# A change to a kernel

A Trainium2 kernel in Tile for eight cores. Each change is traced through the code before it is run; then its result is given, and at the end why.

## The inputs

From the reference program:

~~~python
kernel_name = 'mk_flamingo_gated_d1_seqx_r4_421739'
~~~

The reference program's inputs, by name, type and shape, before any split over the cores:

~~~text
x: bfloat16 [2, 1024, 256]
ctx_1024: bfloat16 [2, 77, 256]
fside_BxS2_0: bfloat16 [2, 77]
g_xattn: bfloat16 [1]
g_ffn: bfloat16 [1]
L0_xattn_Wq: bfloat16 [256, 1024]
L0_xattn_Wk: bfloat16 [256, 1024]
L0_xattn_Wv: bfloat16 [256, 1024]
L0_xattn_Wo: bfloat16 [1024, 256]
L0_ffn_wr: bfloat16 [256, 8]
L0_ffn_br: bfloat16 [8]
L0_ffn_w1: bfloat16 [8, 256, 1024]
L0_ffn_b1: bfloat16 [8, 1024]
L0_ffn_w2: bfloat16 [8, 1024, 256]
L0_ffn_b2: bfloat16 [8, 256]
~~~

## The kernel

This version passes the check below.

~~~python
import concourse.bass as bass
from concourse import mybir
from concourse.libnrt import CoreAddress, get_dma_mask_from_physical
from concourse.masks import make_identity
from concourse.replica_groups import logical_to_physical_core_id
F32 = mybir.dt.float32
BF = mybir.dt.bfloat16
I32 = mybir.dt.int32
F16 = mybir.dt.float16
U32 = mybir.dt.uint32
ALU = mybir.AluOpType
ACT = mybir.ActivationFunctionType
AX = mybir.AxisListType
EPS = 1e-5
def input_shard_spec():
    return {
        "x": ("core_a", ("core_b", "hbm"), None),
        "ctx_1024": ("core_a", None, None),
        "fside_BxS2_0": ("core_a", None),
    }
def kernel(tc, ins, outs):
    nc = tc.nc
    x = ins["x"][0]
    ctx = ins["ctx_1024"][0]
    S = 77
    with tc.sbuf_pool(name="sb", bufs=1) as sb, tc.psum_pool(name="ps", bufs=8) as ps, tc.manual_schedule():
        uid = [0]
        def T(shape, dt, name):
            return sb.tile(shape, dt, name=name)
        zz = T([128, 256], BF, "zz")
        def PB(dt=F32, warm=0):
            uid[0] += 1
            p = ps.tile([128, 512 if dt == F32 else 1024], dt, name=f"ps{uid[0]}", tag="ps")
            o = p[:].bitcast(F32) if dt == BF else p[:]
            for _ in range(warm):
                nc.tensor.matmul(o[:, 0:256], lhsT=zz[:, 0:128], rhs=zz[:], start=True, stop=True)
            return p
        def fill(n):
            PB(F32, n)
        xb = T([128, 2, 256], BF, "xb")
        cb = T([S, 256], BF, "cb")
        Wq = T([128, 2, 1024], BF, "Wq")
        Wk = T([128, 2, 1024], BF, "Wk")
        Wv = T([128, 2, 1024], BF, "Wv")
        Wo = T([128, 8, 256], BF, "Wo")
        W1 = T([128, 8, 2, 1024], BF, "W1")
        W2 = [T([128, 8, 4, 256], BF, f"W2{h}") for h in range(2)]
        ind = T([S, 1], BF, "ind")
        wr = T([128, 2, 8], BF, "wr")
        br = T([128, 8], BF, "br")
        b1 = T([8, 1024], BF, "b1")
        b2 = T([8, 256], BF, "b2")
        gx = T([128, 2], BF, "gx")
        xv = x.rearrange("(t p) f -> p t f", p=128)
        nc.sync.dma_start(out=xb[:, 0], in_=xv[:, 0])
        nc.scalar.dma_start(out=xb[:, 1], in_=xv[:, 1])
        nc.sync.dma_start(out=cb[:], in_=ctx)
        wkv = ins["L0_xattn_Wk"].rearrange("(k p) f -> p k f", p=128)
        wqv = ins["L0_xattn_Wq"].rearrange("(k p) f -> p k f", p=128)
        for a in range(2):
            nc.sync.dma_start(out=Wk[:, :, a * 512:a * 512 + 512], in_=wkv[:, :, a * 512:a * 512 + 512])
            (nc.sync if a else nc.scalar).dma_start(out=Wq[:, :, a * 512:a * 512 + 512], in_=wqv[:, :, a * 512:a * 512 + 512])
        nc.sync.dma_start(out=Wv[:], in_=ins["L0_xattn_Wv"].rearrange("(k p) f -> p k f", p=128))
        nc.scalar.preload_act_table(ACT.Exp)
        nc.sync.dma_start(out=ind[:], in_=ins["fside_BxS2_0"][0].rearrange("(p o) -> p o", o=1))
        nc.sync.dma_start(out=wr[:], in_=ins["L0_ffn_wr"].rearrange("(k p) e -> p k e", p=128))
        nc.sync.dma_start(out=br[:], in_=ins["L0_ffn_br"][None, :].to_broadcast([128, 8]))
        nc.sync.dma_start(out=gx[:, 0:1], in_=ins["g_xattn"][None, :].to_broadcast([128, 1]))
        nc.sync.dma_start(out=gx[:, 1:2], in_=ins["g_ffn"][None, :].to_broadcast([128, 1]))
        nc.sync.dma_start(out=Wo[:], in_=ins["L0_xattn_Wo"].rearrange("(j p) f -> p j f", p=128))
        nc.sync.dma_start(out=b1[:], in_=ins["L0_ffn_b1"][:, :])
        nc.sync.dma_start(out=b2[:], in_=ins["L0_ffn_b2"][:, :])
        for e in range(8):
            nc.sync.dma_start(out=W1[:, e], in_=ins["L0_ffn_w1"][e].rearrange("(k p) f -> p k f", p=128))
        for h in range(2):
            for e in range(8):
                nc.sync.dma_start(out=W2[h][:, e], in_=ins["L0_ffn_w2"][e, h * 512:(h + 1) * 512, :].rearrange("(k p) h -> p k h", p=128))
        nc.vector.memset(zz[:], 0.0)
        ident = T([128, 128], BF, "ident")
        make_identity(nc, ident[:])
        mhalf = T([128, 2], F32, "mhalf")
        nc.vector.memset(mhalf[:], -0.5)
        nmx = [T([128, 128], BF, f"nmx{i}") for i in range(2)]
        for t in nmx:
            nc.vector.memset(t[:], 0.0)
        vb = [T([S, 8, 65], BF, f"vb{n}") for n in range(2)]
        for t in vb:
            nc.vector.memset(t[:, :, 64:65], 1.0)
        ones = T([128, 128], BF, "ones")
        nc.vector.memset(ones[:], 1.0)
        sel = T([128, 8, S], BF, "sel")
        nc.vector.memset(sel[:], 0.0)
        E8 = T([8, 512], BF, "E8")
        nc.vector.memset(E8[:], 0.0)
        mv1 = [T([128, 2], F32, f"mv1{i}") for i in range(2)]
        st1 = [T([128, 6], F32, f"st1{i}") for i in range(2)]
        rs1 = [T([128, 1], F32, f"rs1{i}") for i in range(2)]
        ve1 = [T([128, 1], F32, f"ve1{i}") for i in range(2)]
        for i in range(2):
            nc.vector.bn_stats(out=st1[i][:], in_=xb[:, i])
            nc.vector.bn_aggr(out=mv1[i][:], in_=st1[i][:])
            nc.vector.tensor_scalar(out=ve1[i][:], in0=mv1[i][:, 1:2], scalar1=EPS, scalar2=None, op0=ALU.add)
            nc.gpsimd.tensor_tensor(out=rs1[i][:], in0=ve1[i][:], in1=mhalf[:, 0:1], op=ALU.pow)
        for s in range(2):
            v = sel[64 * s:64 * s + 64]
            nc.gpsimd.affine_select(out=v, in_=v, pattern=[[-1, 8], [0, S]], compare_op=ALU.not_equal, fill=1.0, base=0, channel_multiplier=1)
        triU = T([128, 128], BF, "triU")
        nc.gpsimd.memset(triU[:], 1.0)
        nc.gpsimd.affine_select(out=triU[:], in_=triU[:], pattern=[[1, 128]], compare_op=ALU.is_gt, fill=0.0, base=0, channel_multiplier=-1)
        iota = T([128, 8, 64], F16, "iota")
        nc.gpsimd.iota(iota[:], [[256, 8], [1, 64]], base=0, channel_multiplier=0, allow_small_or_imprecise_dtypes=True)
        iota8 = T([128, 8], F32, "iota8")
        nc.gpsimd.iota(iota8[:], [[1, 8]], base=0, channel_multiplier=0, allow_small_or_imprecise_dtypes=True)
        base = T([128, 2, 8], BF, "base")
        nc.gpsimd.iota(base[:], [[0, 2], [2, 8]], base=0, channel_multiplier=0, allow_small_or_imprecise_dtypes=True)
        e8v = E8[:].rearrange("p (e c) -> p e c", e=8)
        nc.gpsimd.affine_select(out=e8v, in_=e8v, pattern=[[-1, 8], [0, 64]], compare_op=ALU.not_equal, fill=1.0, base=0, channel_multiplier=1)
        iotaO = T([128, 2, 64], F16, "iotaO")
        nc.gpsimd.iota(iotaO[:], [[0, 2], [1, 64]], base=64, channel_multiplier=0, allow_small_or_imprecise_dtypes=True)
        pieces = [(i, h) for i in range(2) for h in range(2)]
        every = [T([64, 7, 256], BF, f"every{i}{h}") for i, h in pieces]
        identf = T([128, 128], F32, "identf")
        wrf = T([128, 2, 8], F32, "wrf")
        nc.gpsimd.tensor_copy(out=identf[:], in_=ident[:])
        nc.gpsimd.tensor_copy(out=wrf[:], in_=wr[:])
        for t in every[0:2]:
            nc.gpsimd.memset(t[:], 0.0)
        xn = [T([128, 256], BF, f"xn{i}") for i in range(2)]
        xnT = [T([128, 2, 128], BF, f"xnT{i}") for i in range(2)]
        cT = T([128, 2, S], BF, "cT")
        qT = {(i, a): T([128, 4, 128], BF, f"qT{i}{a}") for i in range(2) for a in range(2)}
        kT = [T([128, 4, S], BF, f"kT{b}") for b in range(2)]
        indf = T([S, 1], F32, "indf")
        tg = T([128, 2], F32, "tg")
        pc = PB(BF, 14)
        for k in range(2):
            nc.tensor.transpose(pc[:, k * 80:k * 80 + S], cb[:, k * 128:(k + 1) * 128], ident[0:S, 0:S])
        nc.scalar.copy(out=cT[:], in_=pc[:, 0:160].rearrange("p (k s) -> p k s", k=2)[:, :, 0:S])
        def ln1(i):
            nc.vector.tensor_scalar(out=xn[i][:], in0=xb[:, i], scalar1=mv1[i][:, 0:1], scalar2=rs1[i][:], op0=ALU.subtract, op1=ALU.mult)
            px = PB(BF)
            for k in range(2):
                nc.tensor.transpose(px[:, k * 128:k * 128 + 128], xn[i][:, k * 128:(k + 1) * 128], ident[:])
            nc.vector.tensor_copy(out=xnT[i][:], in_=px[:, 0:256].rearrange("p (k t) -> p k t", k=2))
        def kproj(b):
            p = PB()
            for j in range(4):
                for k in range(2):
                    nc.tensor.matmul(p[:, j * S:j * S + S], lhsT=Wk[:, k, (4 * b + j) * 128:(4 * b + j + 1) * 128], rhs=cT[:, k, :], start=(k == 0), stop=(k == 1))
            nc.scalar.copy(out=kT[b][:].rearrange("p j s -> p (j s)"), in_=p[:, 0:4 * S])
        def qproj(i, a):
            p = PB()
            for j in range(4):
                for k in range(2):
                    nc.tensor.matmul(p[:, j * 128:j * 128 + 128], lhsT=Wq[:, k, (4 * a + j) * 128:(4 * a + j + 1) * 128], rhs=xnT[i][:, k, :], start=(k == 0), stop=(k == 1))
            nc.scalar.copy(out=qT[i, a][:].rearrange("p j t -> p (j t)"), in_=p[:])
        pV = {}
        def vproj(n):
            pV[n] = PB()
            for k in range(2):
                nc.tensor.matmul(pV[n][0:S], lhsT=cT[:, k, :], rhs=Wv[:, k, n * 512:(n + 1) * 512], start=(k == 0), stop=(k == 1))
        def vout(n):
            nc.vector.tensor_scalar(out=vb[n][:, :, 0:64], in0=pV[n][0:S].rearrange("p (h d) -> p h d", d=64), scalar1=indf[:], scalar2=None, op0=ALU.mult)
        def q_of(i, a, jj, s):
            return qT[i, a][64 * s:64 * s + 64, jj, :]
        def k_of(a, jj, s):
            return kT[a][64 * s:64 * s + 64, jj, :]
        nmT = [T([128, 128], BF, f"nmT{i}") for i in range(2)]
        def rowmax(i, a, w=0):
            p = [PB(), PB(F32, w)]
            for jj in range(4):
                for s in range(2):
                    nc.tensor.matmul(p[s][:, jj * S:jj * S + S], lhsT=q_of(i, a, jj, s), rhs=k_of(a, jj, s), start=True, stop=True)
            for s in range(2):
                nc.vector.tensor_reduce(out=nmx[i][:, 64 * s + 4 * a:64 * s + 4 * a + 4], in_=p[s][:, 0:4 * S].rearrange("p (j s) -> p j s", s=S), axis=AX.X, op=ALU.max, negate=True)
        def nmt(i, w=0):
            pt = PB(BF, w)
            nc.tensor.transpose(pt[:, 0:128], nmx[i][:], ident[:])
            nc.scalar.copy(out=nmT[i][:], in_=pt[:, 0:128])
        pT = {(i, a, s): T([S, 4, 128], BF, f"pT{i}{a}{s}") for i in range(2) for a in range(2) for s in range(2)}
        psc = {}
        def score(i, a, w=0):
            psc[i, a] = p = [PB(), PB(F32, w)]
            for jj in range(4):
                for s in range(2):
                    nc.tensor.matmul(p[s][0:S, jj * 128:jj * 128 + 128], lhsT=k_of(a, jj, s), rhs=q_of(i, a, jj, s), start=(jj == 0), stop=False)
        def expo(i, a):
            p = psc[i, a]
            for jj in range(4):
                for s in range(2):
                    r = slice(64 * s, 64 * s + 64)
                    nc.tensor.matmul(p[s][0:S, jj * 128:jj * 128 + 128], lhsT=sel[r, 4 * a + jj, :], rhs=nmT[i][r, :], start=False, stop=(jj == 3))
            for s in range(2):
                nc.scalar.activation(pT[i, a, s][:].rearrange("p j t -> p (j t)"), p[s][0:S], ACT.Exp, scale=0.125)
        cx = {(i, a): T([128, 4, 2, 64], BF, f"cx{i}{a}") for i in range(2) for a in range(2)}
        rc = {(i, a, s): T([128, 4], F32, f"rc{i}{a}{s}") for i in range(2) for a in range(2) for s in range(2)}
        cxT = {(i, a): T([128, 4, 128], BF, f"cxT{i}{a}") for i in range(2) for a in range(2)}
        x2 = [T([128, 256], F32, f"x2{i}") for i in range(2)]
        def pv(i, a):
            p = [PB(), PB()]
            for s in range(2):
                for jj in range(4):
                    nc.tensor.matmul(p[s][:, jj * 65:jj * 65 + 65], lhsT=pT[i, a, s][:, jj, :], rhs=vb[a][:, 2 * jj + s, :], start=True, stop=True)
            v = [p[s][:, 0:260].rearrange("p (h d) -> p h d", d=65) for s in range(2)]
            for s in range(2):
                nc.vector.reciprocal(out=rc[i, a, s][:], in_=v[s][:, :, 64])
            for s in range(2):
                nc.vector.tensor_tensor(out=cx[i, a][:, :, s, :], in0=v[s][:, :, 0:64], in1=rc[i, a, s][:, :, None].to_broadcast([128, 4, 64]), op=ALU.mult)
        def cxt(i, a, copy):
            pt = PB(BF)
            for j in range(4):
                nc.tensor.transpose(pt[:, j * 128:(j + 1) * 128], cx[i, a][:, j].rearrange("p s d -> p (s d)"), ident[:])
            copy(out=cxT[i, a][:].rearrange("p j t -> p (j t)"), in_=pt[:, 0:512])
        def pair(shape, dt, name):
            return [T(shape, dt, f"{name}{i}") for i in range(2)]
        mv, st, rs, ve = pair([128, 2], F32, "mv"), pair([128, 6], F32, "st"), pair([128, 1], F32, "rs"), pair([128, 1], F32, "ve")
        nmr, tsc, sc, m8 = pair([128, 1], F32, "nmr"), pair([128, 8], F32, "tsc"), pair([128, 8], F32, "sc"), pair([128, 8], F32, "m8")
        i8, oh, jk, code = pair([128, 8], U32, "i8"), pair([128, 8], BF, "oh"), pair([128, 8], F32, "jk"), pair([128, 1], F32, "code")
        xh, xl, xn2, P = pair([128, 256], BF, "xh"), pair([128, 256], BF, "xl"), pair([128, 256], BF, "xn2_"), pair([128, 512], BF, "P")
        x2T = pair([128, 2, 128], F32, "x2T")
        cs = T([128, 8], F32, "cs")
        pw, pu, pc2 = {}, {}, {}
        ohT = T([8, 256], BF, "ohT")
        b2g = T([8, 256], BF, "b2g")
        def wo(i, a):
            if a == 0:
                pw[i] = PB()
            for j in range(4):
                nc.tensor.matmul(pw[i][:, 0:256], lhsT=cxT[i, a][:, j], rhs=Wo[:, 4 * a + j, :], start=(a == 0 and j == 0), stop=(a == 1 and j == 3))
        def wo_out(i):
            nc.vector.scalar_tensor_tensor(out=x2[i][:], in0=pw[i][:, 0:256], scalar=tg[:, 0:1], in1=xb[:, i], op0=ALU.mult, op1=ALU.add)
        def ln2(i, step):
            if step == 0:
                nc.vector.bn_stats(out=st[i][:], in_=x2[i][:])
            elif step == 1:
                nc.vector.bn_aggr(out=mv[i][:], in_=st[i][:])
            else:
                nc.vector.tensor_scalar(out=ve[i][:], in0=mv[i][:, 1:2], scalar1=EPS, scalar2=None, op0=ALU.add)
                nc.gpsimd.tensor_tensor(out=rs[i][:], in0=ve[i][:], in1=mhalf[:, 0:1], op=ALU.pow)
        def route_t(i):
            pt = PB()
            for k in range(2):
                nc.tensor.transpose(pt[:, k * 128:(k + 1) * 128], x2[i][:, k * 128:(k + 1) * 128], identf[:])
            nc.scalar.copy(out=x2T[i][:].rearrange("p k t -> p (k t)"), in_=pt[:, 0:256])
        def route_u(i):
            pu[i] = u = PB()
            for k in range(2):
                nc.tensor.matmul(u[:, 0:8], lhsT=x2T[i][:, k], rhs=wrf[:, k, :], start=(k == 0), stop=(k == 1))
        def aff(i, step):
            if step == 0:
                nc.vector.tensor_scalar(out=nmr[i][:], in0=mv[i][:, 0:1], scalar1=rs[i][:], scalar2=-1.0, op0=ALU.mult, op1=ALU.mult)
                nc.gpsimd.tensor_scalar(out=xn2[i][:], in0=x2[i][:], scalar1=rs[i][:], scalar2=nmr[i][:], op0=ALU.mult, op1=ALU.add)
            else:
                nc.vector.scalar_tensor_tensor(out=tsc[i][:], in0=cs[:], scalar=nmr[i][:], in1=br[:], op0=ALU.mult, op1=ALU.add)
        def pick(i, step):
            if step == 0:
                nc.vector.scalar_tensor_tensor(out=sc[i][:], in0=pu[i][:, 0:8], scalar=rs[i][:], in1=tsc[i][:], op0=ALU.mult, op1=ALU.add)
            elif step == 1:
                nc.vector.max(out=m8[i][:], in_=sc[i][:])
            elif step == 2:
                nc.vector.max_index(out=i8[i][:], in_max=m8[i][:], in_values=sc[i][:])
            else:
                nc.vector.tensor_scalar(out=oh[i][:], in0=iota8[:], scalar1=i8[i][:, 0:1], scalar2=None, op0=ALU.is_equal)
        def route_c(i):
            pc2[i] = c = PB()
            nc.tensor.matmul(c[:, 0:8], lhsT=ones[:], rhs=base[:, 0], start=True, stop=False)
            if i:
                nc.tensor.matmul(c[:, 0:8], lhsT=ones[:], rhs=oh[0][:], start=False, stop=False)
            nc.tensor.matmul(c[:, 0:8], lhsT=triU[:], rhs=oh[i][:], start=False, stop=True)
        def slot(i, step):
            if step == 0:
                nc.vector.scalar_tensor_tensor(out=jk[i][:], in0=pc2[i][:, 0:8], scalar=1.0, in1=oh[i][:], op0=ALU.mult, op1=ALU.mult, accum_out=code[i][:])
            else:
                nc.vector.tensor_scalar(out=P[i][:], in0=iota[:].rearrange("p e c -> p (e c)"), scalar1=code[i][:], scalar2=None, op0=ALU.is_equal)
        PT = pair([128, 4, 128], BF, "PT")
        def slot_t(i):
            pt = PB(BF)
            for g in range(4):
                nc.tensor.transpose(pt[:, g * 128:g * 128 + 128], P[i][:, g * 128:(g + 1) * 128], ident[:])
            nc.scalar.copy(out=PT[i][:].rearrange("p g t -> p (g t)"), in_=pt[:, 0:512])
        po = {}
        def residual_t():
            pt = PB(BF)
            for i in range(2):
                nc.tensor.transpose(pt[0:8, i * 128:(i + 1) * 128], oh[i][:], ident[:])
            nc.scalar.copy(out=ohT[:], in_=pt[0:8, 0:256])
        def residual(i, step):
            if step == 0:
                po[i] = PB()
                nc.tensor.matmul(po[i][:, 0:256], lhsT=ident[:], rhs=xh[i][:], start=True, stop=False)
            elif step == 1:
                nc.tensor.matmul(po[i][:, 0:256], lhsT=ident[:], rhs=xl[i][:], start=False, stop=False)
            else:
                nc.tensor.matmul(po[i][:, 0:256], lhsT=ohT[:, i * 128:(i + 1) * 128], rhs=b2g[:], start=False, stop=False)
        fill(2)
        ln1(0)
        fill(1)
        kproj(0)
        qproj(0, 0)
        ln1(1)
        kproj(1)
        qproj(0, 1)
        rowmax(0, 0)
        qproj(1, 0)
        rowmax(0, 1)
        qproj(1, 1)
        nc.scalar.copy(out=indf[:], in_=ind[:])
        nc.scalar.activation(tg[:], gx[:], ACT.Tanh)
        rowmax(1, 0)
        score(0, 0)
        nmt(0)
        rowmax(1, 1)
        expo(0, 0)
        score(0, 1)
        vproj(0)
        nmt(1)
        expo(0, 1)
        score(1, 0)
        vout(0)
        expo(1, 0)
        pv(0, 0)
        vproj(1)
        vout(1)
        score(1, 1)
        expo(1, 1)
        pv(0, 1)
        cxt(0, 0, nc.scalar.copy)
        pv(1, 0)
        cxt(0, 1, nc.scalar.copy)
        wo(0, 0)
        pv(1, 1)
        wo(0, 1)
        cxt(1, 0, nc.scalar.copy)
        wo_out(0)
        pcs = PB()
        for k in range(2):
            nc.tensor.matmul(pcs[:, 0:8], lhsT=ones[:], rhs=wr[:, k, :], start=(k == 0), stop=(k == 1))
        cxt(1, 1, nc.vector.tensor_copy)
        wo(1, 0)
        ln2(0, 0)
        nc.vector.tensor_copy(out=cs[:], in_=pcs[:, 0:8])
        ln2(0, 1)
        ln2(0, 2)
        route_t(0)
        wo(1, 1)
        wo_out(1)
        aff(0, 0)
        aff(0, 1)
        route_u(0)
        ln2(1, 0)
        pick(0, 0)
        ln2(1, 1)
        ln2(1, 2)
        pick(0, 1)
        pick(0, 2)
        pick(0, 3)
        fill(3)
        route_t(1)
        fill(2)
        route_u(1)
        route_c(0)
        aff(1, 0)
        slot(0, 0)
        aff(1, 1)
        pick(1, 0)
        slot(0, 1)
        pick(1, 1)
        pick(1, 2)
        pick(1, 3)
        nc.vector.tensor_scalar(out=b2g[:], in0=b2[:], scalar1=tg[0:8, 1:2], scalar2=None, op0=ALU.mult)
        for i in range(2):
            nc.gpsimd.tensor_copy(out=xh[i][:], in_=x2[i][:])
        for i in range(2):
            nc.gpsimd.tensor_tensor(out=xl[i][:], in0=x2[i][:], in1=xh[i][:], op=ALU.subtract)
        b1T = T([128, 8, 8], F32, "b1T")
        pb = PB(BF)
        for f in range(8):
            nc.tensor.transpose(pb[:, 8 * f:8 * f + 8], b1[:, f * 128:(f + 1) * 128], ident[0:8, 0:8])
        nc.scalar.copy(out=b1T[:].rearrange("p f e -> p (f e)"), in_=pb[:, 0:64])
        nc.scalar.preload_act_table(ACT.Gelu)
        fill(4)
        pg = [PB(), PB()]
        for k in range(2):
            nc.tensor.matmul(pg[k][:], lhsT=xn2[0][:, k * 128:(k + 1) * 128], rhs=P[0][:], start=True, stop=False)
        route_c(1)
        pn = PB()
        for i in range(2):
            nc.tensor.matmul(pn[:, 0:8], lhsT=ones[:], rhs=oh[i][:], start=(i == 0), stop=(i == 1))
        slot(1, 0)
        slot(1, 1)
        residual_t()
        slot_t(0)
        for i in range(2):
            residual(i, 0)
        xsT = [T([128, 512], BF, f"xsT{k}") for k in range(2)]
        for k in range(2):
            nc.tensor.matmul(pg[k][:], lhsT=xn2[1][:, k * 128:(k + 1) * 128], rhs=P[1][:], start=False, stop=True)
        nc.scalar.copy(out=xsT[0][:], in_=pg[0][:])
        nc.vector.tensor_copy(out=xsT[1][:], in_=pg[1][:])
        for step in (1, 2):
            for i in range(2):
                residual(i, step)
        slot_t(1)
        cm = T([128, 8], F32, "cm")
        ce = T([128, 8], U32, "ce")
        ef = T([128, 1], F32, "ef")
        oe = T([128, 8], F32, "oe")
        cA, PO = pair([128, 1], F32, "cA"), pair([128, 128], BF, "PO")
        bO = [T([128, 8, 8 >> n], F32, f"bO{n}") for n in range(4)]
        xsO = T([128, 2, 64], BF, "xsO")
        POT = T([128, 2, 128], BF, "POT")
        hO = T([128, 8, 64], BF, "hO")
        hpO = T([128, 8, 64], F32, "hpO")
        W1O = T([128, 2, 1024], BF, "W1O")
        W2O = [T([128, 4, 256], BF, f"W2O{h}") for h in range(2)]
        nc.vector.max(out=cm[:], in_=pn[:, 0:8])
        nc.vector.max_index(out=ce[:], in_max=cm[:], in_values=pn[:, 0:8])
        nc.gpsimd.tensor_copy(out=ef[:], in_=ce[:, 0:1])
        for i in range(2):
            nc.gpsimd.tensor_scalar(out=cA[i][:], in0=ef[:], scalar1=-256.0, scalar2=code[i][:], op0=ALU.mult, op1=ALU.add)
            nc.gpsimd.tensor_scalar(out=PO[i][:], in0=iotaO[:].rearrange("p s c -> p (s c)"), scalar1=cA[i][:], scalar2=None, op0=ALU.is_equal)
        nc.gpsimd.tensor_scalar(out=oe[:], in0=iota8[:], scalar1=ef[:], scalar2=None, op0=ALU.is_equal)
        nc.gpsimd.tensor_tensor(out=bO[0][:], in0=b1T[:], in1=oe[:, None, :].to_broadcast([128, 8, 8]), op=ALU.mult)
        for n in range(3):
            m = 4 >> n
            nc.gpsimd.tensor_tensor(out=bO[n + 1][:], in0=bO[n][:, :, 0:m], in1=bO[n][:, :, m:2 * m], op=ALU.add)
        def over_x():
            p = PB()
            for k in range(2):
                for i in range(2):
                    nc.tensor.matmul(p[:, 64 * k:64 * k + 64], lhsT=xn2[i][:, k * 128:(k + 1) * 128], rhs=PO[i][:, 0:64], start=(k == 0 and i == 0), stop=(k == 1 and i == 1))
            nc.scalar.copy(out=xsO[:].rearrange("p k c -> p (k c)"), in_=p[:, 0:128])
            pt = PB(BF)
            for i in range(2):
                nc.tensor.transpose(pt[:, 128 * i:128 * i + 128], PO[i][:], ident[:])
            nc.scalar.copy(out=POT[:].rearrange("p k c -> p (k c)"), in_=pt[:, 0:256])
        def over_w1():
            p = PB()
            for f in range(8):
                for k in range(2):
                    nc.tensor.matmul(p[:, 64 * f:64 * f + 64], lhsT=W1O[:, k, f * 128:(f + 1) * 128], rhs=xsO[:, k], start=(f == 0 and k == 0), stop=(f == 7 and k == 1))
            nc.vector.tensor_tensor(out=hpO[:], in0=p[:].rearrange("p (e c) -> p e c", e=8), in1=bO[3][:].to_broadcast([128, 8, 64]), op=ALU.add)
            nc.scalar.activation(hO[:], hpO[:], ACT.Gelu)
        def over_w2(k):
            for s in range(2):
                nc.tensor.matmul(pyO[64 * s:64 * s + 64, 0:256], lhsT=hO[:, 2 * k + s], rhs=W2O[k // 2][:, 2 * (k % 2) + s], start=(k == 0), stop=(k == 3))
        for t in every[2:4]:
            nc.gpsimd.memset(t[:], 0.0)
        hT = [T([128, 512], BF, f"hT{f}") for f in range(8)]
        hp = [T([128, 512], F32, f"hp{f}") for f in range(8)]
        for f in range(8):
            p = PB()
            for e in range(8):
                for k in range(2):
                    nc.tensor.matmul(p[:, 64 * e:64 * e + 64], lhsT=W1[:, e, k, f * 128:(f + 1) * 128], rhs=xsT[k][:, 64 * e:64 * e + 64], start=(e == 0 and k == 0), stop=(e == 7 and k == 1))
            nc.vector.tensor_tensor(out=hp[f][:].rearrange("p (e c) -> p e c", e=8), in0=p[:].rearrange("p (e c) -> p e c", e=8), in1=b1T[:, f, :, None].to_broadcast([128, 8, 64]), op=ALU.add)
            nc.scalar.activation(hT[f][:], hp[f][:], ACT.Gelu)
            if f == 3:
                over_x()
            if f == 3:
                ev = nc.vector.value_load(ce[0:1, 0:1], min_val=0, max_val=7)
                nc.vector.tensor_copy(out=W1O[:], in_=W1[:, bass.ds(ev, 1)].rearrange("p o k f -> p (o k) f"))
        over_w1()
        def over_copy(h):
            nc.vector.tensor_copy(out=W2O[h][:], in_=W2[h][:, bass.ds(ev, 1)].rearrange("p o k h -> p (o k) h"))
        over_copy(0)
        yb = [T([128, 256], BF, f"yb{g}") for g in range(4)]
        py = [PB() for g in range(4)]
        def w2(k, g):
            for s in range(2):
                nc.tensor.matmul(py[g][64 * s:64 * s + 64, 0:256], lhsT=hT[k][:, g * 128 + 64 * s:g * 128 + 64 * s + 64], rhs=W2[k // 4][:, 2 * g + s, k % 4], start=(k == 0), stop=(k == 7))
        pyO = PB()
        ybO = T([128, 256], BF, "ybO")
        fo = [T([128, 256], BF, f"fo{i}") for i in range(2)]
        def back(pt, y, last=False):
            for i in range(2):
                for s in range(2):
                    nc.tensor.matmul(po[i][64 * s:64 * s + 64, 0:256], lhsT=pt[i][:, 64 * s:64 * s + 64], rhs=y[:], start=False, stop=last)
        def slots(g):
            back([PT[i][:, g] for i in range(2)], yb[g], last=(g == 3))
        for k in range(4):
            for g in range(4):
                w2(k, g)
        for k in range(2):
            over_w2(k)
        for g in range(4):
            for k in range(4, 8):
                w2(k, g)
            if g % 2:
                nc.vector.tensor_scalar(out=yb[g][:], in0=py[g][:, 0:256], scalar1=tg[:, 1:2], scalar2=None, op0=ALU.mult)
            else:
                nc.scalar.activation(yb[g][:], py[g][:, 0:256], ACT.Copy, scale=tg[:, 1:2])
            if g:
                slots(g - 1)
            if g == 1:
                over_copy(1)
            if g == 2:
                for k in range(2, 4):
                    over_w2(k)
                nc.scalar.activation(ybO[:], pyO[:, 0:256], ACT.Copy, scale=tg[:, 1:2])
        back([POT[:, i] for i in range(2)], ybO)
        slots(3)
        nc.vector.tensor_copy(out=fo[0][:], in_=po[0][:, 0:256])
        nc.scalar.copy(out=fo[1][:], in_=po[1][:, 0:256])
        rows = outs[0][:, :, :].flatten_outer_dims()
        ov = rows.rearrange("(r t p) f -> p r t f", p=128, t=2)
        oh4 = rows.rearrange("(r t h p) f -> h p r t f", p=64, t=2, h=2)
        with tc.collective(replica_groups=[list(range(8))], shared_outs=[t[:] for t in every], sems=4) as cc:
            for arm in tc.SwitchCoreId([mybir.EngineType.Pool], n=128):
                rank = arm.logical % 8
                first = logical_to_physical_core_id(arm.logical - rank)
                if rank:
                    to = CoreAddress.from_physical(first)
                    mask = get_dma_mask_from_physical(arm.pa.phys, first)
                    for n, (i, h) in enumerate(pieces):
                        cc.remote_dma(every[n][:, rank - 1], fo[i][64 * h:64 * h + 64, :], remote_sem=cc.sems[n], pid=to.pnc, routing_id=to.rid, dma_engine_mask=mask)
                else:
                    total = sum(bin(get_dma_mask_from_physical(logical_to_physical_core_id(arm.logical + r), arm.pa.phys)).count("1") for r in range(1, 8))
                    cc.wait_entry_barrier(synchronizes=[t[:] for t in every])
                    for n in range(4):
                        cc.wait_inc(cc.sems[n], total, acquire=[every[n][:]])
        for i in range(2):
            nc.scalar.dma_start(out=ov[:, 0, i], in_=fo[i][:])
        for n, (i, h) in enumerate(pieces):
            nc.sync.dma_start(out=oh4[h, :, 1:8, i], in_=every[n][:])
~~~

## The check

Each version is built for the chip and then run in the instruction-level simulator with its race detector on. The run must end, and the outputs must be finite and agree with the reference within bounds. A version can fail by a data race, a semaphore race, a deadlock, NaN or inf, wrong values, a read of memory that it has not written, or a refusal by the build. The simulator fills memory that was never written with NaN and refuses most reads of bytes that still belong to an earlier tile. Tile gives a tile its slot at its first write; tiles of one tag take their slots in the order in which the code first writes them, while other ready work may be reordered; a deadlock over slots is found when the kernel is built.

## Change 1, to the kernel above

~~~diff
--- before.py
+++ after.py
@@ -119,6 +119,8 @@
         nc.gpsimd.iota(iotaO[:], [[0, 2], [1, 64]], base=64, channel_multiplier=0, allow_small_or_imprecise_dtypes=True)
         pieces = [(i, h) for i in range(2) for h in range(2)]
         every = [T([64, 7, 256], BF, f"every{i}{h}") for i, h in pieces]
+        thr = T([128, 3, 8], F32, "thr")
+        nc.gpsimd.iota(thr[:], [[64, 3], [0, 8]], base=64, channel_multiplier=0, allow_small_or_imprecise_dtypes=True)
         identf = T([128, 128], F32, "identf")
         wrf = T([128, 2, 8], F32, "wrf")
         nc.gpsimd.tensor_copy(out=identf[:], in_=ident[:])
@@ -336,13 +338,13 @@
         for k in range(2):
             nc.tensor.matmul(pcs[:, 0:8], lhsT=ones[:], rhs=wr[:, k, :], start=(k == 0), stop=(k == 1))
         cxt(1, 1, nc.vector.tensor_copy)
+        route_t(0)
         wo(1, 0)
+        wo(1, 1)
         ln2(0, 0)
         nc.vector.tensor_copy(out=cs[:], in_=pcs[:, 0:8])
         ln2(0, 1)
         ln2(0, 2)
-        route_t(0)
-        wo(1, 1)
         wo_out(1)
         aff(0, 0)
         aff(0, 1)
@@ -401,49 +403,86 @@
             for i in range(2):
                 residual(i, step)
         slot_t(1)
+        v24 = T([128, 3, 8], F32, "v24")
         cm = T([128, 8], F32, "cm")
         ce = T([128, 8], U32, "ce")
-        ef = T([128, 1], F32, "ef")
-        oe = T([128, 8], F32, "oe")
-        cA, PO = pair([128, 1], F32, "cA"), pair([128, 128], BF, "PO")
-        bO = [T([128, 8, 8 >> n], F32, f"bO{n}") for n in range(4)]
-        xsO = T([128, 2, 64], BF, "xsO")
-        POT = T([128, 2, 128], BF, "POT")
-        hO = T([128, 8, 64], BF, "hO")
-        hpO = T([128, 8, 64], F32, "hpO")
-        W1O = T([128, 2, 1024], BF, "W1O")
-        W2O = [T([128, 4, 256], BF, f"W2O{h}") for h in range(2)]
-        nc.vector.max(out=cm[:], in_=pn[:, 0:8])
-        nc.vector.max_index(out=ce[:], in_max=cm[:], in_values=pn[:, 0:8])
-        nc.gpsimd.tensor_copy(out=ef[:], in_=ce[:, 0:1])
-        for i in range(2):
-            nc.gpsimd.tensor_scalar(out=cA[i][:], in0=ef[:], scalar1=-256.0, scalar2=code[i][:], op0=ALU.mult, op1=ALU.add)
-            nc.gpsimd.tensor_scalar(out=PO[i][:], in0=iotaO[:].rearrange("p s c -> p (s c)"), scalar1=cA[i][:], scalar2=None, op0=ALU.is_equal)
-        nc.gpsimd.tensor_scalar(out=oe[:], in0=iota8[:], scalar1=ef[:], scalar2=None, op0=ALU.is_equal)
-        nc.gpsimd.tensor_tensor(out=bO[0][:], in0=b1T[:], in1=oe[:, None, :].to_broadcast([128, 8, 8]), op=ALU.mult)
-        for n in range(3):
-            m = 4 >> n
-            nc.gpsimd.tensor_tensor(out=bO[n + 1][:], in0=bO[n][:, :, 0:m], in1=bO[n][:, :, m:2 * m], op=ALU.add)
-        def over_x():
-            p = PB()
-            for k in range(2):
+        more = T([128, 1], I32, "more")
+        nc.vector.tensor_tensor(out=v24[:], in0=pn[:, None, 0:8].to_broadcast([128, 3, 8]), in1=thr[:], op=ALU.subtract)
+        nc.vector.max(out=cm[:], in_=v24[:].rearrange("p j e -> p (j e)"))
+        nc.vector.max_index(out=ce[:], in_max=cm[:], in_values=v24[:].rearrange("p j e -> p (j e)"))
+        class Block:
+            def __init__(self, n, bank=None):
+                self.n, self.bank = n, bank
+                self.ef, self.oe = T([128, 1], F32, f"ef{n}"), T([128, 8], F32, f"oe{n}")
+                self.c, self.P = pair([128, 1], F32, f"c{n}_"), pair([128, 128], BF, f"P{n}_")
+                self.b = [T([128, 8, 8 >> m], F32, f"b{n}{m}") for m in range(4)]
+                self.xs = T([128, 2, 64], BF, f"xs{n}")
+                self.PT = T([128, 2, 128], BF, f"PT{n}_")
+                self.h, self.hp = T([128, 8, 64], BF, f"h{n}"), T([128, 8, 64], F32, f"hp{n}")
+                self.W1 = T([128, 2, 1024], BF, f"W1{n}")
+                self.W2 = [T([128, 4, 256], BF, f"W2{n}{h}") for h in range(2)]
+                self.y = T([128, 256], BF, f"y{n}")
+            def find(self, eng):
+                eng.tensor_copy(out=self.ef[:], in_=ce[:, self.n:self.n + 1])
+                self.e = ce
+                sh = self.ef
+                if self.n:
+                    j, e, sh = (T([128, 1], F32, f"{v}{self.n}") for v in ("j", "e", "sh"))
+                    g = T([128, 1], F32, f"g{self.n}")
+                    self.e = T([128, 8], U32, f"eu{self.n}")
+                    eng.tensor_scalar(out=g[:], in0=self.ef[:], scalar1=8.0, scalar2=None, op0=ALU.is_ge)
+                    eng.tensor_scalar(out=j[:], in0=self.ef[:], scalar1=16.0, scalar2=g[:], op0=ALU.is_ge, op1=ALU.add)
+                    eng.tensor_scalar(out=g[:], in0=j[:], scalar1=-8.0, scalar2=self.ef[:], op0=ALU.mult, op1=ALU.add)
+                    eng.tensor_copy(out=self.ef[:], in_=g[:])
+                    eng.tensor_copy(out=self.e[:, self.n:self.n + 1], in_=g[:])
+                    eng.tensor_scalar(out=sh[:], in0=j[:], scalar1=0.25, scalar2=g[:], op0=ALU.mult, op1=ALU.add)
                 for i in range(2):
-                    nc.tensor.matmul(p[:, 64 * k:64 * k + 64], lhsT=xn2[i][:, k * 128:(k + 1) * 128], rhs=PO[i][:, 0:64], start=(k == 0 and i == 0), stop=(k == 1 and i == 1))
-            nc.scalar.copy(out=xsO[:].rearrange("p k c -> p (k c)"), in_=p[:, 0:128])
-            pt = PB(BF)
-            for i in range(2):
-                nc.tensor.transpose(pt[:, 128 * i:128 * i + 128], PO[i][:], ident[:])
-            nc.scalar.copy(out=POT[:].rearrange("p k c -> p (k c)"), in_=pt[:, 0:256])
-        def over_w1():
-            p = PB()
-            for f in range(8):
+                    eng.tensor_scalar(out=self.c[i][:], in0=sh[:], scalar1=-256.0, scalar2=code[i][:], op0=ALU.mult, op1=ALU.add)
+                    eng.tensor_scalar(out=self.P[i][:], in0=iotaO[:].rearrange("p s c -> p (s c)"), scalar1=self.c[i][:], scalar2=None, op0=ALU.is_equal)
+                eng.tensor_scalar(out=self.oe[:], in0=iota8[:], scalar1=self.ef[:], scalar2=None, op0=ALU.is_equal)
+                eng.tensor_tensor(out=self.b[0][:], in0=b1T[:], in1=self.oe[:, None, :].to_broadcast([128, 8, 8]), op=ALU.mult)
+                for n in range(3):
+                    m = 4 >> n
+                    eng.tensor_tensor(out=self.b[n + 1][:], in0=self.b[n][:, :, 0:m], in1=self.b[n][:, :, m:2 * m], op=ALU.add)
+            def psum(self, dt=F32):
+                if self.bank is None:
+                    return PB(dt)
+                return self.bank if dt == F32 else self.bank[:].bitcast(dt)
+            def gather(self):
+                p = self.psum()
                 for k in range(2):
-                    nc.tensor.matmul(p[:, 64 * f:64 * f + 64], lhsT=W1O[:, k, f * 128:(f + 1) * 128], rhs=xsO[:, k], start=(f == 0 and k == 0), stop=(f == 7 and k == 1))
-            nc.vector.tensor_tensor(out=hpO[:], in0=p[:].rearrange("p (e c) -> p e c", e=8), in1=bO[3][:].to_broadcast([128, 8, 64]), op=ALU.add)
-            nc.scalar.activation(hO[:], hpO[:], ACT.Gelu)
-        def over_w2(k):
-            for s in range(2):
-                nc.tensor.matmul(pyO[64 * s:64 * s + 64, 0:256], lhsT=hO[:, 2 * k + s], rhs=W2O[k // 2][:, 2 * (k % 2) + s], start=(k == 0), stop=(k == 3))
+                    for i in range(2):
+                        nc.tensor.matmul(p[:, 64 * k:64 * k + 64], lhsT=xn2[i][:, k * 128:(k + 1) * 128], rhs=self.P[i][:, 0:64], start=(k == 0 and i == 0), stop=(k == 1 and i == 1))
+                nc.scalar.copy(out=self.xs[:].rearrange("p k c -> p (k c)"), in_=p[:, 0:128])
+                pt = self.psum(BF)
+                for i in range(2):
+                    nc.tensor.transpose(pt[:, 128 * i:128 * i + 128], self.P[i][:], ident[:])
+                nc.scalar.copy(out=self.PT[:].rearrange("p k c -> p (k c)"), in_=pt[:, 0:256])
+            def copy_w1(self):
+                self.ev = nc.vector.value_load(self.e[0:1, self.n:self.n + 1], min_val=0, max_val=7)
+                nc.vector.tensor_copy(out=self.W1[:], in_=W1[:, bass.ds(self.ev, 1)].rearrange("p o k f -> p (o k) f"))
+            def copy_w2(self, h):
+                nc.vector.tensor_copy(out=self.W2[h][:], in_=W2[h][:, bass.ds(self.ev, 1)].rearrange("p o k h -> p (o k) h"))
+            def w1(self):
+                p = self.psum()
+                for f in range(8):
+                    for k in range(2):
+                        nc.tensor.matmul(p[:, 64 * f:64 * f + 64], lhsT=self.W1[:, k, f * 128:(f + 1) * 128], rhs=self.xs[:, k], start=(f == 0 and k == 0), stop=(f == 7 and k == 1))
+                nc.vector.tensor_tensor(out=self.hp[:], in0=p[:].rearrange("p (e c) -> p e c", e=8), in1=self.b[3][:].to_broadcast([128, 8, 64]), op=ALU.add)
+                nc.scalar.activation(self.h[:], self.hp[:], ACT.Gelu)
+            def w2(self, half):
+                if half == 0:
+                    self.py = self.psum()
+                for k in range(2 * half, 2 * half + 2):
+                    for s in range(2):
+                        nc.tensor.matmul(self.py[64 * s:64 * s + 64, 0:256], lhsT=self.h[:, 2 * k + s], rhs=self.W2[half][:, 2 * (k - 2 * half) + s], start=(k == 0), stop=(k == 3))
+                if half:
+                    nc.scalar.activation(self.y[:], self.py[:, 0:256], ACT.Copy, scale=tg[:, 1:2])
+            def back(self):
+                back([self.PT[:, i] for i in range(2)], self.y)
+        blk = Block(0)
+        blk.find(nc.gpsimd)
+        nc.vector.tensor_scalar(out=more[:], in0=cm[:, 1:2], scalar1=0.0, scalar2=None, op0=ALU.is_gt)
         for t in every[2:4]:
             nc.gpsimd.memset(t[:], 0.0)
         hT = [T([128, 512], BF, f"hT{f}") for f in range(8)]
@@ -456,21 +495,15 @@
             nc.vector.tensor_tensor(out=hp[f][:].rearrange("p (e c) -> p e c", e=8), in0=p[:].rearrange("p (e c) -> p e c", e=8), in1=b1T[:, f, :, None].to_broadcast([128, 8, 64]), op=ALU.add)
             nc.scalar.activation(hT[f][:], hp[f][:], ACT.Gelu)
             if f == 3:
-                over_x()
-            if f == 3:
-                ev = nc.vector.value_load(ce[0:1, 0:1], min_val=0, max_val=7)
-                nc.vector.tensor_copy(out=W1O[:], in_=W1[:, bass.ds(ev, 1)].rearrange("p o k f -> p (o k) f"))
-        over_w1()
-        def over_copy(h):
-            nc.vector.tensor_copy(out=W2O[h][:], in_=W2[h][:, bass.ds(ev, 1)].rearrange("p o k h -> p (o k) h"))
-        over_copy(0)
+                blk.gather()
+                blk.copy_w1()
+        blk.w1()
+        blk.copy_w2(0)
         yb = [T([128, 256], BF, f"yb{g}") for g in range(4)]
         py = [PB() for g in range(4)]
         def w2(k, g):
             for s in range(2):
                 nc.tensor.matmul(py[g][64 * s:64 * s + 64, 0:256], lhsT=hT[k][:, g * 128 + 64 * s:g * 128 + 64 * s + 64], rhs=W2[k // 4][:, 2 * g + s, k % 4], start=(k == 0), stop=(k == 7))
-        pyO = PB()
-        ybO = T([128, 256], BF, "ybO")
         fo = [T([128, 256], BF, f"fo{i}") for i in range(2)]
         def back(pt, y, last=False):
             for i in range(2):
@@ -481,8 +514,19 @@
         for k in range(4):
             for g in range(4):
                 w2(k, g)
-        for k in range(2):
-            over_w2(k)
+        blk.w2(0)
+        with tc.If(nc.values_load(more[0:1, 0:1], engines=[mybir.EngineType.PE, mybir.EngineType.DVE, mybir.EngineType.Activation], min_val=0, max_val=1) > 0):
+            bank = PB()
+            for n in (1, 2):
+                rare = Block(n, bank)
+                rare.find(nc.vector)
+                rare.gather()
+                rare.copy_w1()
+                rare.w1()
+                for half in range(2):
+                    rare.copy_w2(half)
+                    rare.w2(half)
+                rare.back()
         for g in range(4):
             for k in range(4, 8):
                 w2(k, g)
@@ -493,12 +537,10 @@
             if g:
                 slots(g - 1)
             if g == 1:
-                over_copy(1)
+                blk.copy_w2(1)
             if g == 2:
-                for k in range(2, 4):
-                    over_w2(k)
-                nc.scalar.activation(ybO[:], pyO[:, 0:256], ACT.Copy, scale=tg[:, 1:2])
-        back([POT[:, i] for i in range(2)], ybO)
+                blk.w2(1)
+        blk.back()
         slots(3)
         nc.vector.tensor_copy(out=fo[0][:], in_=po[0][:, 0:256])
         nc.scalar.copy(out=fo[1][:], in_=po[1][:, 0:256])
~~~

### Trace

1. The diff, in order.
 - `thr` [128,3,8] F32 is added, with a Pool iota.
 - `route_t(0)` moves ahead of `wo(1, 0)`, and `wo(1, 1)` ahead of `ln2(0, 0)`; this touches tag "ps".
 - `v24`, `more` and class `Block` replace the O tiles. `ce` now holds indices into 24 values.
 - `blk.find(nc.gpsimd)` and `more` are computed before the f loop.
 - `over_x`, `over_w1`, `over_copy` and `over_w2` become methods. `pyO` becomes `blk.py`.
 - A `tc.If` on PE, DVE and Activation is added, with one PSUM tile `bank` and Blocks 1 and 2.
 - The tail calls `blk.copy_w2(1)`, `blk.w2(1)` and `blk.back()`.

2. Moved routing. Does `route_t(0)` read `x2[0]` before it is written? `wo_out(0)` stands earlier, after both `wo(0, 0)` and `wo(0, 1)`. `wo(1, 1)` reads `cxT[1,1]`, written by `cxt(1, 1, nc.vector.tensor_copy)` just above. The PSUM order is now pcs, cxt's pt, route's pt, pw[1]. These four fit together in the tag's eight slots, and the holders before them are drained by instructions written earlier, so no slot cycle forms. `route_u(0)` still follows the copy into `x2T[0]`.

3. Are the thresholds right? The iota `[[64, 3], [0, 8]]` with base 64 gives 64, 128, 192, each repeated 8 times. `v24[j,e]` is count_e − 64(j+1). The subtract has one PSUM input (`pn`) and one SBUF input, which VectorE allows. Counts up to 256 are exact in F32. The largest value always has j=0, because a larger j subtracts more from the same expert. So `ce[:,0]` lies in 0..7, and `value_load` with max_val=7 holds for block 0.

4. Block 0 indices. `code` is 128·2e + rank = 256e + rank. With sh = ef, c = rank for the chosen expert, and `iotaO` 64..127 picks ranks 64..127, as the removed code did. For n=1, index 11 gives g=1, j=1, g=11−8=3, sh=3.25, so c = code − 832 = rank − 64 and ranks 128..191 match. For index 18, j=2, e=2, sh=2.5. Neighbour experts: at j=2 the next expert gives 256+rank−128 ≥ 128, which is no match; the previous one gives a negative number. With 256 tokens there are at most three positive blocks, so Blocks 0, 1 and 2 suffice. A block whose value is not positive has a zero P and adds zero through PT.

5. Operands. `g` as `scalar2` is [128,1] F32, the dtype the pointer operands share. `more` is an I32 SBUF tile written by DVE from `cm[:,1:2]`. `find` on Pool touches only SBUF (`ce`, `code`, `b1T`, `iotaO`). `self.e[:, n:n+1]` is written before `value_load` reads that same column; the other columns are never read. The method `back` resolves to the kernel's `back`, bound before the first call.

6. Tile names. The names `b10`, `W10`, `W200`, `c0_0`, `P0_0`, `PT0_` differ from `b1`, `W1`, `W20`, `P0`, `PT0`. One coincides: Block's `f"hp{n}"` and the list's `f"hp{f}"`, hp0 to hp2. Does one tag with one slot deadlock or overwrite? Both are 2048 B. `hp[0]` is first written at f=0 and last read by its Gelu. Block 0's is first written in `blk.w1()`, after the loop. The slot goes at the first write, not at `tile()`, so the earlier creation of Block's tile claims nothing. hp1 and hp2 are first written again inside the If, after f=1 and f=2 have released them. The sharing is sequential and closes.

7. SBUF in bytes per partition, 32-byte padded.
 - zz through gx 86656; ident through E8 5440 → 92096.
 - Statistics, triU, iotas 1856 → 93952; every 14336 → 108288; thr, identf, wrf 672 → 108960.
 - xn, xnT, cT, qT, kT, indf, tg, nmT 8320 → 117280.
 - pT, cx, rc, cxT, x2 18688 → 135968.
 - Routing tiles, xh, xl, xn2, P, x2T, cs, ohT, b2g 8992 → 144960.
 - PT, b1T, xsT, v24, cm, ce, more 4544 → 149504.
 - Block without hp 11616 (W1 4096, W2 4096, h 1024, P 512, PT 512, y 512, b 480, xs 256, rest 128), three of them 34848 → 184352; j, e, sh, g, eu twice 320 → 184672.
 - hT 8192, hp 16384, yb 2048, fo 1024 → 212320.
 
 The Trainium skill's SBUF page gives about 208 KiB usable. The margin is about 500 B, counting hp once because of its shared tag. It fits on printed lines; small builder constants are not printed.

8. PSUM slots at the If. Live are po[0], po[1], four py, `blk.py` and `bank`: eight of eight. `blk.w1`'s p was released by its DVE add, and the eighth slot comes free before the If without anything from inside it. Every psum request in a rare Block returns `bank`, and no PB call follows the If. No wait on a ninth slot arises.

9. Reuse of `bank`. The gather matmuls start only at k=0, i=0, which clears the bank's bits; the later columns overwrite and then accumulate. `xs` is copied out, then the transposes overwrite the same tile, and Tile orders that write after the read. `w1` starts once at f=0, k=0. `w2` starts once for each 64-partition half, and those are different quadrants. The Trainium skill's PSUM page says the clear covers the bank times the written quadrants, so s=1 does not clear s=0. Between half 0 and half 1 only an SBUF copy happens. `rare.back` accumulates into po with start=False, stop=False, while `slots(3)` still carries the stop.

10. The If itself. Its engines are PE, DVE and Activation, and the body uses those three: `find(nc.vector)`, matmuls, scalar copies and activations. No Pool or DMA instruction is inside. `blk.ev` is loaded before the If on DVE and stays valid for `copy_w2(1)` after it, since each Block loads its own value. py's groups stay open across the block in banks that the If does not touch. Reads of rare tiles after it: none, so a skipped branch leaves nothing unwritten in use.

11. Tail. `blk.w2(1)` at g=2 follows `copy_w2(1)` at g=1 and writes `y`; `blk.back()` then reads `y` and `PT`, both written. Inner index `2 * (k - 2 * half) + s` runs 0..3, matching the four slices.

12. Weighing. No race, uninitialised read or slot cycle was found. The riskiest new access is the shared hp0 slot, closed by the first-write rule and the f=0 Gelu being its last reader. The remaining doubt is the margin of about 500 B and the builder's handling of the conditional. The forecast is a pass.

Verdict before the run: it passes the check (chance of passing: 73 in 100).

### Result

The version passed the check.

## Why change 1 passed

A near version deadlocked:

~~~text
concourse.bass_interp.DeadlockException: Deadlock detected!
Tile ps81_1108 (needed by I-1068, BassTileConditionalBlock from kernel.py::514) is waiting for a slot of tag 'ps' of pool 'ps' (bufs=8); only 7 of that tag's slots are held (by ps62_743, ps63_745, ps76_1013, ps77_1014, ps78_1015, ps79_1016, ps80_1051), but this control-flow block can't start until as many are free as its body uses.
If the tiles on a line above must be live at the same time, raise bufs= for their tag or give some of them another tag.
Core 0, ins I-1257, InstMatmult from kernel.py::502 deadlocked waiting for instruction I-1068, BassTileConditionalBlock from kernel.py::514 to start in instruction I-1257
[cut]
~~~

From that version to this one:

~~~diff
--- before.py
+++ after.py
@@ -412,6 +412,6 @@
         nc.vector.max_index(out=ce[:], in_max=cm[:], in_values=v24[:].rearrange("p j e -> p (j e)"))
         class Block:
-            def __init__(self, n):
-                self.n = n
+            def __init__(self, n, bank=None):
+                self.n, self.bank = n, bank
                 self.ef, self.oe = T([128, 1], F32, f"ef{n}"), T([128, 8], F32, f"oe{n}")
                 self.c, self.P = pair([128, 1], F32, f"c{n}_"), pair([128, 128], BF, f"P{n}_")
@@ -445,11 +445,15 @@
                     m = 4 >> n
                     eng.tensor_tensor(out=self.b[n + 1][:], in0=self.b[n][:, :, 0:m], in1=self.b[n][:, :, m:2 * m], op=ALU.add)
+            def psum(self, dt=F32):
+                if self.bank is None:
+                    return PB(dt)
+                return self.bank if dt == F32 else self.bank[:].bitcast(dt)
             def gather(self):
-                p = PB()
+                p = self.psum()
                 for k in range(2):
                     for i in range(2):
                         nc.tensor.matmul(p[:, 64 * k:64 * k + 64], lhsT=xn2[i][:, k * 128:(k + 1) * 128], rhs=self.P[i][:, 0:64], start=(k == 0 and i == 0), stop=(k == 1 and i == 1))
                 nc.scalar.copy(out=self.xs[:].rearrange("p k c -> p (k c)"), in_=p[:, 0:128])
-                pt = PB(BF)
+                pt = self.psum(BF)
                 for i in range(2):
                     nc.tensor.transpose(pt[:, 128 * i:128 * i + 128], self.P[i][:], ident[:])
@@ -461,5 +465,5 @@
                 nc.vector.tensor_copy(out=self.W2[h][:], in_=W2[h][:, bass.ds(self.ev, 1)].rearrange("p o k h -> p (o k) h"))
             def w1(self):
-                p = PB()
+                p = self.psum()
                 for f in range(8):
                     for k in range(2):
@@ -469,5 +473,5 @@
             def w2(self, half):
                 if half == 0:
-                    self.py = PB()
+                    self.py = self.psum()
                 for k in range(2 * half, 2 * half + 2):
                     for s in range(2):
@@ -513,6 +517,7 @@
         blk.w2(0)
         with tc.If(nc.values_load(more[0:1, 0:1], engines=[mybir.EngineType.PE, mybir.EngineType.DVE, mybir.EngineType.Activation], min_val=0, max_val=1) > 0):
+            bank = PB()
             for n in (1, 2):
-                rare = Block(n)
+                rare = Block(n, bank)
                 rare.find(nc.vector)
                 rare.gather()
~~~

The riskiest place is the `tc.If` body's demand on tag 'ps'. Ahead of it seven of the eight slots are held: `po[0]`, `po[1]`, the four `py` tiles and Block 0's `py`. All seven are still written or read after the branch, by `w2(k, g)`, `slots`, `blk.w2(1)` and `back`, so none can be freed before it.

The deciding rule comes from the message: the block "can't start until as many are free as its body uses". In the near version each rare Block called `PB()` four times (`p` and `pt` in `gather`, `p` in `w1`, `self.py` in `w2`), eight calls over n = 1, 2. The message lists seven holders, ps62, ps63 and ps76 to ps80, and a conditional block waiting with ps81. One free slot was too few, and I-1257, after the branch, waited for I-1068 to start. How the builder counts the body's need is not printed.

Here `bank = PB()` is the only 'ps' tile the body takes, and `psum` returns it or its bitcast for each stage, so one free slot is enough. Reuse within the bank is sequential: each result is copied out or consumed before the next stage overwrites it. Chip behaviour: not run.

The trace in hindsight. Step 8 decided the case: seven tiles plus `bank` fill all eight slots, and the near run's list of holders matches its count. Step 9 supports it by showing the single bank reused in order. The pass settles two doubts of step 12, the margin of about 500 B, and the building of the conditional. Step 8 took its count from live tiles and did not have the rule that a whole block waits for its slots. Step 6 supposed that equal names share a tag. Whether the test inputs entered the branch is not shown.

To carry over. When a change places PSUM work inside a Tile `tc.If`, count the tiles of that tag still live after the branch and compare the remaining slots with what the body takes, because the block cannot start until they are free.
